# A change to a kernel

A Trainium2 kernel in raw Bass. Each change is traced through the code before it is run; then its result is given, and at the end why.

## The inputs

From the reference program:

~~~python
kernel_name = 'mk_xattn_ffn_d2_seqx_r8_0dfbd4'
~~~

The reference program's inputs, by name, type and shape:

~~~text
x: float32 [4, 256, 256]
ctx_2048: float32 [4, 256, 256]
L0_ffn_router_w: float32 [32, 256]
L0_ffn_router_b: float32 [32]
L0_ffn_gate_w: float32 [32, 192, 256]
L0_ffn_up_w: float32 [32, 192, 256]
L0_ffn_down_w: float32 [32, 256, 192]
L0_ffn_shared_gate_w: float32 [192, 256]
L0_ffn_shared_up_w: float32 [192, 256]
L0_ffn_shared_down_w: float32 [256, 192]
L1_xattn_gamma: float32 []
L1_ffn_gate_w: float32 [8, 256]
L1_ffn_w1: float32 [8, 176, 256]
L1_ffn_w2: float32 [8, 176, 256]
L1_ffn_w3: float32 [8, 256, 176]
L1_ffn_sw1: float32 [352, 256]
L1_ffn_sw2: float32 [352, 256]
L1_ffn_sw3: float32 [256, 352]
~~~

## The kernel

This version passes the check below. Parts that the changes do not touch are left out, as marked.

~~~python
from contextlib import ExitStack
import numpy as np
import concourse.bass as bass
from concourse import mybir
ALU = mybir.AluOpType
ACT = mybir.ActivationFunctionType
AX = mybir.AxisListType
F32 = mybir.dt.float32
F16 = mybir.dt.float16
BF16 = mybir.dt.bfloat16
I32 = mybir.dt.int32
U32 = mybir.dt.uint32
P = 128
BLOCK = 64
LN_EPS = 1e-5
FP8_MAX = 448.0
ACT_EPS = 1e-4
W_EPS = 1e-6
ROUTED_SCALE = 1.8
BUFS = 4
EARLY = 9
HEAD = 32
CHUNKS = 4
class Moe:
    def __init__(self, name, E, K, half, shared, n_tok):
        self.name, self.E, self.K, self.J, self.S = name, E, K, half, shared
        most = (n_tok * K + BLOCK * E - 1) // BLOCK
        self.tiles = -(-most // 2)
        self.full = n_tok * K // BLOCK
        self.blocks = 2 * self.tiles
        self.gu = 2 * 2 * 2 * half
def mk_xattn_ffn(nc, x, ctx, ctxT, router_w0, router_b0, w_gu0, w_dn0, gamma, router_w1, w_gu1, w_dn1, out):
    NT, _, H = x.shape
    C = H // P
    n_tok = NT * P
    NB = ctx.shape[0]
    HPT = P // HEAD
    nheads = NT * HPT
    SCALE = float(HEAD) ** -0.5
    L0 = Moe("m0", router_w0.shape[2], 4, w_dn0.shape[0], 1, n_tok)
    L1 = Moe("m1", router_w1.shape[2], 2, w_dn1.shape[0], 2, n_tok)
    for L in (L0, L1):
        L.stride = L.gu + 2 * H
    L0.known, L1.known = NT // 2, NT - 2
    with ExitStack() as es:
        def sb(name, shape, dt=F32):
            return es.enter_context(nc.sbuf_tensor(name, shape, dt))
        def sem(name):
            return es.enter_context(nc.semaphore(name))
        bank = [es.enter_context(nc.psum_tensor(f"bank{i}", [P, 512], F32)) for i in range(8)]
        W_COLS = (L0.S + L0.E) * L0.stride
        arena = sb("arena", [P, W_COLS])
        x_sb = sb("x_sb", [P, NT, H])
        xn = sb("xn", [P, NT, H])
        ident = sb("ident", [P, P])
        ident16 = sb("ident16", [P, P], BF16)
        tri2 = sb("tri2", [P, 2, P], BF16)
# ... lines 58 to 92 left out
        def routed(name, shape_of, dt=F32, rows=P):
            flat = sb(name, [rows, max(int(np.prod(shape_of(L))) for L in (L0, L1))], dt)
            for L in (L0, L1):
                shape = shape_of(L)
                v = flat[:, 0:int(np.prod(shape))]
                small[L.name][name] = v.rearrange("p (t k) -> p t k", t=shape[0]) if len(shape) == 2 else v
# ... lines 99 to 116 left out
        def part(at, cols):
            return arena[:, at:at + cols], at + cols
        LATE = 5
# ... lines 120 to 132 left out
        RS = {}
        for L, at in ((L0, late0), (L1, L1_SCRATCH_AT)):
# ... lines 135 to 154 left out
        _, at = part(at, (L1.S + L1.E) * L1.stride)
# ... lines 156 to 168 left out
        WIDE = L1.S * 2 * L1.J
# ... lines 170 to 177 left out
        def held_rows(n):
            return min(WIDE - held_units[n][1] * P, P)
# ... lines 180 to 183 left out
        for L in (L0, L1):
# ... lines 185 to 187 left out
        xn_d = {L.name: nc.dram_tensor(L.name + "_xn", (n_tok, H), F32, kind="Internal").ap() for L in (L0, L1)}
        homes = (n_tok + 1) * max(L0.K, L1.K)
        ys_d = {L.name: nc.dram_tensor(L.name + "_ys", (homes + L.tiles * P, H), F32, kind="Internal").ap() for L in (L0, L1)}
# ... lines 191 to 195 left out
        w_shared, w_early, w_late, w1_in = sem("w_shared"), sem("w_early"), sem("w_late"), sem("w1_in")
# ... lines 197 to 199 left out
        amc_ready, amcT_done, diag_ready, amb_done = (sem(n) for n in ("amc_ready", "amcT_done", "diag_ready", "amb_done"))
        rin_ready, xs_ready, wq_ready, wf_ready, xf_ready, xq_ready, xqT_done, xqT_sb, xp_done, x1_ready = (
            sem(n) for n in ("rin_ready", "xs_ready", "wq_ready", "wf_ready", "xf_ready", "xq_ready", "xqT_done", "xqT_sb", "xp_done", "x1_ready"))
        rows_home = [sem(f"rows_home{i}") for i in range(4)]
        def returned(L, t):
            return rows_home[t % 4], 16 * ((0 if L is L0 else NT // 4) + t // 4 + 1)
        routed_once = {n: sem(f"routing_{n}") for n in "mask counts ntiles starts cmp owner tokens table_e table".split()}
        M = {}
        for L in (L0, L1):
# ... lines 209 to 212 left out
            m["y_stored"] = [sem(f"{L.name}_y_stored{i}") for i in range(BUFS)]
            m.update(routed_once, nth=1 if L is L0 else 2)
            M[L.name] = m
            if L is L1:
                continue
            m["early"] = {n: sem(f"{L.name}_early_{n}") for n in
                          "g_done evacuated h_ready ht_done hT_copied d_done y_copied added".split()}
            m["after"] = {n: sem(f"{L.name}_after_{n}") for n in
# ... lines 221 to 236 left out
        every = {"m0": [(i, t) for i in range(L0.S) for t in range(NT)], "m1": []}
        n_early = {"m0": 4, "m1": 0}
        assert max(n_early.values()) <= BUFS
        n_mid = {"m0": 1, "m1": 0}
        early_work = {n: every[n][:n_early[n]] for n in every}
        last_work = {"m0": every["m0"][n_early["m0"] + n_mid["m0"]:], "m1": []}
        after_work = {n: every[n][n_early[n]:len(every[n]) - len(last_work[n])] for n in every}
        def held_banks(n):
            return (4, 5) if n == 0 else (2 * (1 - n % 2), 2 * (1 - n % 2) + 1)
        def inverse_deviation(engine, link, tiles, scale):
# ... lines 247 to 251 left out
            for _ in range(3):
                link(engine.tensor_tensor(w, h, r, ALU.mult))
                link(engine.tensor_tensor(w, w, r, ALU.mult))
                if engine is nc.vector:
                    link(engine.scalar_tensor_tensor(out=r, in0=w, scalar=1.5, in1=r, op0=ALU.add, op1=ALU.mult))
                else:
                    link(engine.tensor_scalar(w, w, 1.5, None, ALU.add))
                    link(engine.tensor_tensor(r, w, r, ALU.mult))
        chains = [(-2, (1,), True, -1), (-1, (2,), True, 2), (2, (3,), True, 6), (6, (4,), True, 10), (10, (5,), True, 14),
                  (14, (6,), True, 18), (18, (7,), True, 22),
                  (20, (0, 1), False, 24), (23, (2, 3), False, 28), (27, (4, 5), False, 31)]
        @block.sync
        def _(sp):
# ... lines 265 to 267 left out
            def experts(L, a, b, w_gu, w_dn, done):
                w = arena[:, a * L.stride:b * L.stride].rearrange("p (e c) -> p e c", c=L.stride)
                sp.dma_start(w[:, :, 0:L.gu], w_gu[:, a:b, :]).then_inc(done, 16)
                sp.dma_start(w[0:L.J, :, L.gu:L.stride], w_dn[:, a:b, :]).then_inc(done, 16)
            def store_xn(L):
                m = M[L.name]
                if L is L1:
                    sp.wait_ge(m["xn_ready"], NT - 2)
                    sp.wait_ge(last_ready, 2)
                else:
                    sp.wait_ge(m["xn_ready"], NT)
                sp.dma_start(xn_d[L.name].rearrange("(t p) h -> p t h", p=P), xn[:]).then_inc(m["xn_stored"], 16)
            def shared_rows(L, s):
                m, t = M[L.name], last_work[L.name][s - L.tiles][1]
                sp.wait_ge(m["t_done"], s - BUFS + 1)
                sp.dma_start(xg[:, s % BUFS, :], xn_d[L.name][t * P:(t + 1) * P, :]).then_inc(m["rows_in"][s % BUFS], 16)
            def store_tiles(L):
                m = M[L.name]
                for s in range(L.tiles):
                    sp.wait_ge(m["y_copied"], s + 1)
                    if L.tiles - BUFS < s + 1 <= L.tiles - BUFS + len(last_work[L.name]):
                        shared_rows(L, s + BUFS)
                    if L is L0 and kv_free <= s + 1 < kv_free + 2 * NB:
                        b, second_half = divmod(s + 1 - kv_free, 2)
                        if second_half:
# ... lines 293 to 298 left out
            def rows_of_tokens(L):
                for t in range(NT):
                    if t >= 4:
                        sp.wait_ge(*returned(L, t - 4))
                    at = (t * P + 1) * L.K
                    sp.dma_start(back_rows[L.name][:, t], ys_d[L.name][at:at + P * L.K, :].rearrange(
                        "(p k) h -> p k h", k=L.K)).then_inc(returned(L, t)[0], 16)
# ... lines 306 to 314 left out
            experts(L0, n0 - LATE, n0 - last, w_gu0, w_dn0, w_late)
            sp.wait_ge(M["m0"]["early"]["g_done"], n_early["m0"])
            sp.wait_ge(M["m0"]["after"]["g_done"], n_mid["m0"])
            experts(L0, n0 - last, n0, w_gu0, w_dn0, w_late)
# ... lines 319 to 350 left out
        def _(pool):
            step = [0]
            def link(ins):
                step[0] += 1
                ins.then_inc(pool_step, 1)
                pool.wait_ge(pool_step, step[0])
            link(nc.gpsimd.memset(ident[:], 0.0))
            link(nc.gpsimd.memset(ident16[:], 0.0))
            link(nc.gpsimd.memset(ones16[:], 1.0))
            link(nc.gpsimd.memset(ones32[:], 1.0))
            for i in (ident, ident16):
                nc.gpsimd.affine_select(out=i[:], in_=i[:], compare_op=ALU.not_equal, fill=1.0, base=0,
                                        pattern=[[-1, P]], channel_multiplier=1).then_inc(consts, 1)
# ... lines 364 to 367 left out
            for buf, pattern, rows in ((iota16, [[1, P]], 0), (iota_e, [[1, L0.E]], 0), (thr, [[BLOCK, n_tok // BLOCK]], 0),
                                       (spare, [[P, L0.tiles]], 1), (tokid, [[P, NT]], 1)):
                ins = nc.gpsimd.iota(buf[:], pattern, base=1 if buf is tokid else homes if buf is spare else 0, channel_multiplier=rows,
                                     allow_small_or_imprecise_dtypes=True)
                if buf is thr:
                    link(ins)
                    ins = nc.gpsimd.memset(thr[:, 0:1], -1.0)
                ins.then_inc(consts, 1)
            def early_shared(L):
                q, work = M[L.name]["early"], early_work[L.name]
                for n in range(len(work)):
                    pool.wait_ge(q["evacuated"], n + 1)
                    if n >= 2:
                        pool.wait_ge(q["ht_done"], n - 1)
                    nc.gpsimd.tensor_tensor(hh[:, n % 2, 0:2 * L.J], sg[:, n % 2, 0:2 * L.J], up[:, n % 2, 0:2 * L.J],
                                            ALU.mult).then_inc(q["h_ready"], 1)
            def early_add(L, n):
                q, t = M[L.name]["early"], early_work[L.name][n][1]
                pool.wait_ge(q["y_copied"], n + 1)
                nc.gpsimd.tensor_tensor(x_sb[:, t, :], x_sb[:, t, :], ysb[:, n, :], ALU.add).then_inc(q["added"], 1)
            def gathers(L):
# ... lines 389 to 392 left out
                def home(s):
                    pool.wait_ge(m["y_copied"], s + 1)
                    nc.gpsimd.indirect_dma_start(
                        out=ys_d[L.name], out_offset=bass.IndirectOffsetOnAxis(ap=dest[:, s:s + 1], axis=0),
                        in_=ysb[:, s % BUFS, :], in_offset=None).then_inc(m["y_stored"][s % BUFS], 16)
                for s in range(L.tiles):
                    b = s % BUFS
                    if s >= BUFS:
                        pool.wait_ge(m["t_done"], s - BUFS + 1)
                        if s - BUFS < n_early[L.name]:
                            early_add(L, s - BUFS)
                    nc.gpsimd.indirect_dma_start(
# ... lines 405 to 412 left out
            def deviations(i):
                _, tiles, asked, _ = chains[i]
                a, b = tiles[0], tiles[-1] + 1
                pool.wait_ge(stats_ready, i + 1)
                inverse_deviation(nc.gpsimd, link, tiles, SCALE if asked else 1.0)
                link(nc.gpsimd.tensor_tensor(nmr[:, a:b], mv[:, a:b, 0], rstd[:, a:b], ALU.mult))
                nc.gpsimd.tensor_scalar(nmr[:, a:b], nmr[:, a:b], -1.0, None, ALU.mult).then_inc(rstd_ready, 1)
# ... lines 420 to 425 left out
        def _(act):
            act.dma_start(v_c.rearrange("p (b k n) -> p b k n", b=NB, k=C),
                          ctxT.rearrange("b (k p) n -> p b k n", p=P)).then_inc(ctxT_in, 16)
            act.dma_start(rw0[:], router_w0).then_inc(small_in, 16)
            act.dma_start(rb0[:], router_b0.to_broadcast([P, L0.E])).then_inc(small_in, 16)
            act.dma_start(rw1[:], router_w1).then_inc(small_in, 16)
            act.dma_start(gamma_sb[:], gamma.to_broadcast([P, 1])).then_inc(small_in, 16)
            def normalise(t, done):
                nc.scalar.activation(xn[:, t, :], x_sb[:, t, :], ACT.Identity, bias=nmr[:, t:t + 1],
                                     scale=rstd[:, t:t + 1]).then_inc(done, 1)
            act.wait_ge(ln_ready, 1)
            for t in range(NT):
                normalise(t, ln1_done)
            def scaled(block_of, scale, done):
                nc.scalar.activation(block_of, block_of, ACT.Copy, scale=scale).then_inc(done, 1)
            for i in range(2):
                act.wait_ge(rin_ready, i + 1)
                for a in range(8 * i, 8 * i + 8):
                    scaled(v_x[:, a * P:(a + 1) * P], rin_x[:, a:a + 1], xs_ready)
            act.wait_ge(wq_ready, 1)
            for a in range(16):
                scaled(v_c[:, a * P:(a + 1) * P], safe_c[:, a:a + 1], wf_ready)
            for i in range(2):
                act.wait_ge(xq_ready, i + 1)
                for a in range(8 * i, 8 * i + 8):
                    scaled(v_x[:, a * P:(a + 1) * P], amx[:, a:a + 1], xf_ready)
                for j in range(2):
                    act.wait_ge(xqT_done, 2 * i + j + 1)
                    nc.scalar.activation(xqT[i][:, 2 * j:2 * j + 2].rearrange("p t k m -> p (t k m)"), bank[j][:],
                                         ACT.Copy).then_inc(xqT_sb, 1)
            def router_copies(L, pairs):
                m = M[L.name]
                for i in pairs:
                    act.wait_ge(m["rt_T"], i + 1)
                    nc.scalar.activation(RS[L.name]["xT"][:, 2 * i:2 * i + 2].rearrange("p t c m -> p (t c m)"),
                                         bank[i % 2][:], ACT.Copy).then_inc(m["rt_Tsb"], 1)
            def hT_out(L, q, n):
                act.wait_ge(q["ht_done"], n + 1)
                if n >= 2:
                    act.wait_ge(q["d_done"], n - 1)
                nc.scalar.activation(hT[0:L.J, n % 2].rearrange("p a m -> p (a m)"), bank[6][0:L.J, 0:2 * P],
                                     ACT.Copy).then_inc(q["hT_copied"], 1)
            def early_shared(L, start=0, end=None):
                q, J2, N = M[L.name]["early"], 2 * L.J, len(early_work[L.name])
                for n in range(start, N + 1 if end is None else end):
                    if n >= 1:
                        hT_out(L, q, n - 1)
                    if n < N:
                        act.wait_ge(q["g_done"], n + 1)
                        if n >= 2:
                            act.wait_ge(q["h_ready"], n - 1)
                        nc.scalar.activation(sg[:, n % 2, 0:J2], bank[4 + n % 2][:, 0:J2], ACT.Silu)
                        nc.scalar.activation(up[:, n % 2, 0:J2], bank[4 + n % 2][:, J2:2 * J2],
                                             ACT.Copy).then_inc(q["evacuated"], 1)
                    if L is L0 and n == 0:
                        act.wait_ge(M["m0"]["exp_in"], 1)
                        nc.scalar.activation(small["m0"]["rw"][:], small["m0"]["rw"][:],
                                             ACT.Exp).then_inc(M["m0"]["exp_out"], 1)
                    if n >= 1:
                        act.wait_ge(q["d_done"], n)
                        nc.scalar.activation(ysb[:, n - 1, :], bank[7][:, 0:H], ACT.Copy).then_inc(q["y_copied"], 1)
            def after_shared(L, a, b):
                q, J2 = M[L.name]["after"], 2 * L.J
                for n in range(a, b + 1):
                    if n > a:
                        hT_out(L, q, n - 1)
                    if n < b:
                        act.wait_ge(q["g_done"], n + 1)
                        if n >= 2:
                            act.wait_ge(q["h_ready"], n - 1)
                        nc.scalar.activation(sg[:, n % 2, 0:J2], bank[4 + n % 2][:, 0:J2],
                                             ACT.Silu).then_inc(q["evacuated"], 1)
            def tiles(L):
                m, d = M[L.name], small[L.name]
                top = (L.S + L.E - 1) * L.stride
                def gu_second(s):
                    off = act.value_load(d["etab"][0:1, 2 * s + 1:2 * s + 2], min_val=0, max_val=top)
                    if s >= 2:
                        act.wait_ge(m["g_done"], s - 1)
                    if L is L0 and s == late_tile:
                        act.wait_ge(w_late, 64)
                    nc.scalar.activation(second[L.name][0][:, s % 2, :], arena[:, bass.ds(off, L.gu)],
                                         ACT.Copy).then_inc(m["gu_second"], 1)
                def xT_copy(s):
                    act.wait_ge(m["t_done"], s + 1)
                    if s >= 2:
                        act.wait_ge(m["g_done"], s - 1)
                    nc.scalar.activation(xT[:, s % 2].rearrange("p c m -> p (c m)"), bank[s % 2][:, 0:H],
                                         ACT.Copy).then_inc(m["xT_copied"], 1)
                act.wait_ge(m["xn_stored"], 16)
                act.wait_ge(m["table_e"], m["nth"])
                gu_second(0)
                xT_copy(0)
                every_tile = L.tiles + len(last_work[L.name])
                for s in range(every_tile):
                    if s + 1 < L.tiles:
                        gu_second(s + 1)
                    if s + 1 < every_tile:
                        xT_copy(s + 1)
                    act.wait_ge(m["g_done"], s + 1)
                    if s >= 2:
                        act.wait_ge(m["h_ready"], s - 1)
                    nc.scalar.activation(sg[:, s % 2, 0:2 * L.J], bank[2 + s % 2][:, 0:2 * L.J],
                                         ACT.Silu).then_inc(m["sg_ready"], 1)
            for i in range(2):
                act.wait_ge(ln_ready, i + 2)
# ... lines 532 to 538 left out
            def softmax_exp(g):
                act.wait_ge(nm_ready, g + 1)
                if g >= 4:
                    act.wait_ge(tp_done, g - 3)
                t, h = divmod(g, HPT)
                if t >= 2:
                    act.wait_ge(inv_ready, t - 1)
                for q in range(2):
                    nc.scalar.activation(pr_sb[:, g % 4, q, :], bank[g % 4][:, q * H:(q + 1) * H], ACT.Exp,
                                         bias=nm[:, g % 4, q:q + 1],
                                         accum_out=sum_sb[:, t % 2, q, h:h + 1]).then_inc(p_raw, 1)
            def pT_copy(g):
                act.wait_ge(tp_done, g + 1)
                if g >= 2 * HPT:
                    act.wait_ge(av_done, g // HPT - 1)
                nc.scalar.activation(pT_sb[:, g % (2 * HPT)].rearrange("p k q -> p (k q)"), bank[4 + g % 2][:],
                                     ACT.Copy).then_inc(pT_ready, 1)
# ... lines 556 to 561 left out
            for g in range(nheads):
# ... lines 563 to 567 left out
                for i, (_, tiles_of, asked, turn) in enumerate(chains):
                    if asked and turn == g:
                        act.wait_ge(rstd_ready, i + 1)
                        for t in tiles_of:
# ... lines 572 to 577 left out
            def held_gate(n):
                act.wait_ge(held_g, n + 1)
                if n >= 2:
                    act.wait_ge(held_m, n - 1)
                r = held_rows(n)
                nc.scalar.activation(held_sg[0:r, n % 2, :], bank[held_banks(n)[0]][0:r, :], ACT.Silu).then_inc(held_s, 1)
# ... lines 584 to 589 left out
        def _(dve):
            step = [0]
            def link(ins):
                step[0] += 1
                ins.then_inc(dve_step, 1)
                dve.wait_ge(dve_step, step[0])
            V = nc.vector
            def statistics(tiles, arrived=None):
                for t in tiles:
                    if arrived is not None and t % 2 == 0:
                        dve.wait_ge(arrived[t // 2], 16)
                    ins = V.bn_stats(st[:, t, :], x_sb[:, t, :])
                link(ins)
                for t in tiles:
                    ins = V.bn_aggr(mv[:, t, :], st[:, t, :])
                return ins
            def normalise(tiles, done=None):
                for t in tiles:
                    ins = V.tensor_scalar(xn[:, t, :], x_sb[:, t, :], mv[:, t, 0:1], rstd[:, t:t + 1],
                                          ALU.subtract, ALU.mult)
                    if done is not None:
                        ins.then_inc(done, 1)
                return ins
            def layernorm(tiles, done=None):
                link(statistics(tiles))
                inverse_deviation(V, link, tiles, 1.0)
                return normalise(tiles, done)
            def power_of_two(c, v):
                link(V.tensor_scalar(c.bitcast(I32), v.bitcast(I32), 0x7F800000, None, ALU.bitwise_and))
                return V.tensor_scalar(c, c, 2.0 ** -6, 1.5 * 2.0 ** 20, ALU.max, ALU.mult)
            link(statistics(range(NT // 2), batch_in))
            dve.wait_ge(ctxT_in, 16)
            ctx16 = v_c.rearrange("p (a n) -> p a n", n=P)
            V.tensor_reduce(amc[:], ctx16, AX.X, ALU.max, apply_absolute_value=True).then_inc(amc_ready, 1)
            link(statistics(range(NT // 2, NT), batch_in))
            dve.wait_ge(consts, 9)
            dve.wait_ge(amcT_done, 1)
            link(V.tensor_reduce(col16[0:16, :], bank[2][0:16, 0:P], AX.X, ALU.max))
            V.tensor_scalar(diag[0:16, :], ident[0:16, 0:16], col16[0:16, :], None, ALU.mult).then_inc(diag_ready, 1)
            def negated_means(a, b, done):
                V.scalar_tensor_tensor(out=nmr[:, a:b], in0=mv[:, a:b, 0], scalar=-1.0, in1=rstd[:, a:b],
                                       op0=ALU.mult, op1=ALU.mult).then_inc(done, 1)
# ... lines 632 to 641 left out
            for i in range(2):
                a, b = 8 * i, 8 * i + 8
                dve.wait_ge(ln1_done, NT // 2 * (i + 1))
                link(V.tensor_reduce(amx[:, a:b], xn16[:, a:b], AX.X, ALU.max, apply_absolute_value=True))
                link(V.tensor_scalar(amx[:, a:b], amx[:, a:b], ACT_EPS, None, ALU.max))
                link(V.reciprocal(rin_x[:, a:b], amx[:, a:b]))
# ... lines 648 to 653 left out
            for i in range(2):
                v, c = v_x[:, i * n:(i + 1) * n], c_x[:, i * n:(i + 1) * n]
                dve.wait_ge(xs_ready, 8 * (i + 1))
                link(power_of_two(c, v))
                link(V.tensor_tensor(v, v, c, ALU.add))
# ... lines 659 to 675 left out
            def routing(L):
                m, d, r = M[L.name], small[L.name], RS[L.name]
                E, K = L.E, L.K
                if L is L0:
                    dve.wait_ge(small_in, 64)
                cut = L.known
                for a, b, held in ((0, cut, bank[2]), (cut, NT, bank[3])):
                    n, lg = b - a, held[:, 0:NT * E].rearrange("p (t e) -> p t e", t=NT)
                    dve.wait_ge(m["logits"], b)
                    if L is L0:
                        link(V.tensor_tensor(d["lg"][:, a:b, :], lg[:, a:b, :],
                                             rb0[:].unsqueeze(1).broadcast_to([P, n, E]), ALU.add))
# ... lines 688 to 701 left out
                V.tensor_tensor(d["rw"][:], d["top"][:, :, 0:K], d["top"][:, :, 0:1].broadcast_to([P, NT, K]),
                                ALU.subtract).then_inc(m["exp_in"], 1)
                if L is L1:
                    V.tensor_tensor(d["lg"][:], d["lg"][:], d["top"][:, :, 0:1].broadcast_to([P, NT, E]),
                                    ALU.subtract).then_inc(m["exp_in"], 1)
# ... lines 707 to 762 left out
            def tiles(L, between=None):
# ... lines 764 to 766 left out
                def dn_second(s):
                    off = dve.value_load(d["etab"][0:1, 2 * s + 1:2 * s + 2], min_val=0, max_val=top)
                    if s >= 1:
                        dve.wait_ge(m["d_done"], s)
                    if L is L0 and s == late_tile:
                        dve.wait_ge(w_late, 64)
                    V.tensor_copy(second[L.name][1], arena[0:L.J, bass.ds(off + L.gu, 2 * H)]).then_inc(m["dn_second"], 1)
                def ht_copy(s):
                    dve.wait_ge(m["ht_done"], s + 1)
                    if s >= 2:
                        dve.wait_ge(m["d_done"], s - 1)
                    V.tensor_copy(hT[0:L.J, s % 2].rearrange("p a m -> p (a m)"),
                                  bank[4 + s % 2][0:L.J, 0:2 * P]).then_inc(m["hT_copied"], 1)
                def y_copy(s):
                    dve.wait_ge(m["d_done"], s + 1)
                    if s >= L.tiles:
                        t = last_work[L.name][s - L.tiles][1]
                        V.tensor_tensor(x_sb[:, t, :], x_sb[:, t, :], bank[6 + s % 2][:, 0:H],
                                        ALU.add).then_inc(m["y_copied"], 1)
                        return
                    if s >= BUFS:
                        dve.wait_ge(m["y_stored"][s % BUFS], 16 * (s // BUFS))
                    elif s < n_early[L.name]:
                        dve.wait_ge(m["early"]["added"], s + 1)
                    V.tensor_copy(ysb[:, s % BUFS, :], bank[6 + s % 2][:, 0:H]).then_inc(m["y_copied"], 1)
                dve.wait_ge(m["xn_stored"], 16)
# ... lines 793 to 795 left out
                for s in range(every_tile):
# ... lines 797 to 805 left out
                    if s < L.tiles:
                        dn_second(s)
                    if between is not None and s in between:
                        between[s]()
                ht_copy(every_tile - 1)
                y_copy(every_tile - 1)
            def combine(L, t):
                m, d, rows = M[L.name], small[L.name], back_rows[L.name]
                dve.wait_ge(*returned(L, t))
                for k in range(L.K):
                    ins = V.scalar_tensor_tensor(out=x_sb[:, t, :], in0=rows[:, t, k, :], scalar=d["rw"][:, t, k:k + 1],
                                                 in1=x_sb[:, t, :], op0=ALU.mult, op1=ALU.add)
                    if k < L.K - 1:
                        link(ins)
                return ins
# ... lines 821 to 825 left out
            def routed_shares():
                d = small["m0"]
                dve.wait_ge(M["m0"]["exp_out"], 1)
                link(V.tensor_reduce(d["s2"][:], d["rw"][:], AX.X, ALU.add))
                link(V.reciprocal(d["s2"][:], d["s2"][:]))
                link(V.tensor_scalar(d["s2"][:], d["s2"][:], ROUTED_SCALE, None, ALU.mult))
                link(V.tensor_tensor(d["rw"][:], d["rw"][:], d["s2"][:].unsqueeze(2).broadcast_to([P, NT, L0.K]), ALU.mult))
# ... lines 833 to 836 left out
            def head_max(g):
                dve.wait_ge(s_done, g + 1)
                if g >= 4:
                    dve.wait_ge(p_raw, 2 * g - 6)
                V.tensor_reduce(nm[:, g % 4, :], bank[g % 4][:].rearrange("p (q k) -> p q k", q=2),
                                AX.X, ALU.max, negate=True).then_inc(nm_ready, 1)
            def head_inverses(t):
                dve.wait_ge(p_raw, 2 * HPT * (t + 1))
                if t >= 2:
                    dve.wait_ge(av_done, t - 1)
                V.reciprocal(inv_sb[:, t % 2], sum_sb[:, t % 2]).then_inc(inv_ready, 1)
            def tile_out(t):
                dve.wait_ge(av_done, t + 1)
                V.tensor_scalar(att_sb, bank[6 + t % 2][:, 0:H], gamma_sb[:], None, ALU.mult).then_inc(att_raw, 1)
                dve.wait_ge(att_raw, t + 1)
                V.tensor_tensor(att_sb, att_sb, bank[6 + t % 2][:, H:2 * H], ALU.mult).then_inc(att_ready, 1)
                dve.wait_ge(att_ready, t + 1)
                V.tensor_tensor(x_sb[:, t, :], x_sb[:, t, :], att_sb, ALU.add).then_inc(x3_ready, 1)
            def take(t, half=None):
                if half != 1:
                    dve.wait_ge(*returned(L0, t))
                for k in range(L0.K) if half is None else range(half * 2, half * 2 + 2):
                    V.scalar_tensor_tensor(out=x_sb[:, t, :], in0=back_rows["m0"][:, t, k, :],
                                           scalar=small["m0"]["rw"][:, t, k:k + 1], in1=x_sb[:, t, :],
                                           op0=ALU.mult, op1=ALU.add).then_inc(x2_ready, 1)
                    dve.wait_ge(x2_ready, t * L0.K + k + 1)
            dve.wait_ge(M["m0"]["y_copied"], end)
            def queries(tiles):
                link(statistics(tiles))
                inverse_deviation(V, link, tiles, SCALE)
                negated_means(tiles[0], tiles[-1] + 1, chain_ready)
# ... lines 868 to 875 left out
            for g in range(nheads):
                t, h = divmod(g + 12, HPT)
                if t < NT and h == 0:
                    take(t, 0)
                elif t < NT and h == 2:
                    take(t, 1)
                if g % HPT == 2:
                    head_inverses(g // HPT)
                for i, (given, tiles_of, asked, turn) in enumerate(chains):
                    if given == g:
                        statistics(tiles_of).then_inc(stats_ready, 1)
                    if turn == g and not asked:
                        dve.wait_ge(rstd_ready, i + 1)
                        normalise(tiles_of, M["m1"]["xn_ready"])
                if g + 4 < nheads:
                    head_max(g + 4)
                if g % HPT == 2 and g > HPT:
                    t = g // HPT - 1
                    tile_out(t)
                    dve.wait_ge(x3_ready, t + 1)
            tile_out(NT - 1)
            dve.wait_ge(x3_ready, NT)
            layernorm([NT - 2, NT - 1], last_ready)
            routing(L1)
            def held_up(n):
                r = held_rows(n)
                dve.wait_ge(held_s, n + 1)
                V.tensor_tensor(held_h[0:r, n, :], held_sg[0:r, n % 2, :], bank[held_banks(n)[1]][0:r, :],
                                ALU.mult).then_inc(held_m, 1)
            def held_add(t, done, count, sums):
                dve.wait_ge(held_y, count)
                V.tensor_tensor(x_sb[:, t, :], x_sb[:, t, :], sums, ALU.add).then_inc(done, 1)
            held_up(0)
            for t in range(4):
                held_add(t, held_added, 2 * (t // 2) + 2, bank[6 + t // 2][:, t % 2 * H:(t % 2 + 1) * H])
            dve.wait_ge(w1_in, w1_all)
            tiles(L1)
            d = small["m1"]
            dve.wait_ge(M["m1"]["exp_out"], 2)
            link(V.tensor_reduce(d["s2"][:], d["lg"][:], AX.X, ALU.add))
            link(V.reciprocal(d["s2"][:], d["s2"][:]))
            link(V.tensor_tensor(d["rw"][:], d["rw"][:], d["s2"][:].unsqueeze(2).broadcast_to([P, NT, L1.K]), ALU.mult))
            dve.wait_ge(held_added, 4)
            takes = {2: range(4), 3: (4, 5), 4: (6, 7)}
            for n in range(1, len(held_units)):
                held_up(n)
                if n == 3:
                    for t in range(4):
                        held_add(t, out_ready, 4 + t + 1, bank[4 + t][:, 0:H])
                for t in takes.get(n, ()):
                    link(combine(L1, t))
            for t in range(4, NT):
                held_add(t, out_ready, 4 + t + 1, bank[t][:, 0:H])
        @block.tensor
        def _(pe):
            T = nc.tensor
            pe.wait_ge(consts, 9)
            pe.wait_ge(amc_ready, 1)
            T.transpose(bank[2][0:16, 0:P], amc[:], ident[:]).then_inc(amcT_done, 1)
            pe.wait_ge(diag_ready, 1)
            T.matmul(bank[3][:, 0:16], ones32[0:16, :], diag[0:16, :], start=True, stop=True).then_inc(amb_done, 1)
            def turn_quantised(pair):
                pe.wait_ge(xf_ready, 4 * (pair + 1))
                if pair >= 2:
                    pe.wait_ge(xqT_sb, pair - 1)
                for a in range(4):
                    ins = T.transpose(bank[pair % 2][:, a * P:(a + 1) * P], v_x[:, (4 * pair + a) * P:(4 * pair + a + 1) * P],
                                      ident[:])
                ins.then_inc(xqT_done, 1)
            def project(pair):
                pe.wait_ge(xqT_sb, pair + 1)
                pe.wait_ge(wf_ready, 4 * (pair + 1))
                for t in (2 * pair, 2 * pair + 1):
                    if t >= 4:
                        pe.wait_ge(x1_ready, t - 3)
                    for k in range(C):
                        ins = T.matmul(bank[4 + t % 4][:, 0:H], xqT[t // 4][:, t % 4, k, :], w_q[:, pair, k, :],
                                       start=(k == 0), stop=(k == C - 1))
                    ins.then_inc(xp_done, 1)
            turn_quantised(0)
            turn_quantised(1)
            project(0)
            turn_quantised(2)
            project(1)
            turn_quantised(3)
            project(2)
            project(3)
            def shared_steps(L, part, a, b, start, end):
                q = M[L.name][part]
                work = (early_work if part == "early" else after_work)[L.name]
                J2 = 2 * L.J
                for n in range(start, end):
                    if n > a:
                        pe.wait_ge(q["h_ready"], n)
                        if n >= 2:
                            pe.wait_ge(q["hT_copied"], n - 1)
                        for h in range(2):
                            ins = T.transpose(bank[6][0:L.J, h * P:(h + 1) * P], hh[:, (n - 1) % 2, h * L.J:(h + 1) * L.J],
                                              ident[:])
                        ins.then_inc(q["ht_done"], 1)
                    if n < b:
                        i, t = work[n]
                        if n >= 2:
                            pe.wait_ge(q["evacuated"], n - 1)
                            pe.wait_ge(q["h_ready"], n - 1)
                        for c in range(C):
                            at = i * L.stride + c * 2 * J2
                            ins = T.matmul(bank[4 + n % 2][:, 0:2 * J2], RS[L.name]["xT"][:, t, c, :],
                                           arena[:, at:at + 2 * J2], start=(c == 0), stop=(c == C - 1))
                        ins.then_inc(q["g_done"], 1)
                    if n > a:
                        pe.wait_ge(q["hT_copied"], n)
                        if n >= 2:
                            pe.wait_ge(q["y_copied" if part == "early" else "added"], n - 1)
                        elif part == "after":
                            pe.wait_ge(M[L.name]["early"]["y_copied"], n_early[L.name])
                        for h in range(2):
                            at = work[n - 1][0] * L.stride + L.gu + h * H
                            ins = T.matmul(bank[7][:, 0:H], hT[0:L.J, (n - 1) % 2, h, :], arena[0:L.J, at:at + H],
                                           start=(h == 0), stop=(h == 1))
                        ins.then_inc(q["d_done"], 1)
            def turn_rows(L, i):
                m = M[L.name]
                if L is L1 and i == NT // 2 - 1:
                    pe.wait_ge(last_ready, 2)
                else:
                    pe.wait_ge(m["xn_ready"], 2 * i + 2)
                if i >= 2:
                    pe.wait_ge(m["rt_Tsb"], i - 1)
                for t in (2 * i, 2 * i + 1):
                    for c in range(C):
                        at = ((t % 2) * C + c) * P
                        ins = T.transpose(bank[i % 2][:, at:at + P], xn[:, t, c * P:(c + 1) * P], ident[:])
                ins.then_inc(m["rt_T"], 1)
            def held_product(n, up, c):
                half, q = held_units[n]
                r, at = held_rows(n), c * 2 * WIDE + up * WIDE + q * P
                return T.matmul(bank[held_banks(n)[up]][0:r, :], arena[:, at:at + r], RS["m1"]["xT"][:, 4 * half:4 * half + 4, c, :],
                                start=(c == 0), stop=(c == C - 1))
            def held_gate_up(n):
                if n >= 3:
                    pe.wait_ge(held_m, n - 1)
                for up in range(2):
                    for c in range(C):
                        ins = held_product(n, up, c)
                ins.then_inc(held_g, 1)
            def held_down(n, i, out, start, stop):
                q, r = held_units[n][1], held_rows(n)
                ins = T.matmul(out, held_h[0:r, n, i * P:(i + 1) * P], arena[0:r, held_dn + q * H:held_dn + (q + 1) * H],
                               start=start, stop=stop)
                if stop:
                    ins.then_inc(held_y, 1)
            def routing(L, rw, w_in, turned=0):
                m, d, r = M[L.name], small[L.name], RS[L.name]
                E, K = L.E, L.K
                for i in range(turned, 2):
                    turn_rows(L, i)
                for i in range(NT // 2):
                    if L is L0 and i == 2:
                        turn_rows(L, 2)
                        turn_rows(L, 3)
                    elif L is L1 and i == 1:
                        turn_rows(L, 2)
                    elif L is L1 and i == 3:
                        pe.wait_ge(*w_in)
                        held_product(0, 0, 0)
                        turn_rows(L, 3)
                    pe.wait_ge(m["rt_Tsb"], i + 1)
                    for t in (2 * i, 2 * i + 1):
                        o = bank[2 if t < L.known else 3][:, t * E:(t + 1) * E]
                        for c in range(C):
                            ins = T.matmul(o, r["xT"][:, t, c, :], rw[:, c, :], start=(c == 0), stop=(c == C - 1))
                        ins.then_inc(m["logits"], 1)
                N = n_early[L.name]
                pe.wait_ge(*w_in)
                if L is L0:
                    shared_steps(L, "early", 0, N, 0, 1)
                else:
                    pe.wait_ge(att_ready, NT)
                pe.wait_ge(m["mask"], m["nth"])
                for t in range(NT):
                    ins = T.matmul(bank[3][0:E, 0:1], d["m16"][:, t, :], ones16[:, 0:1], start=(t == 0), stop=(t == NT - 1))
                ins.then_inc(m["counts"], 1)
                T.matmul(bank[2][:, 0:NT * E], tri16[:], d["m16"][:].rearrange("p t e -> p (t e)"), start=True, stop=False,
                         skip_group_check=True)
                for t in range(NT - 1):
                    n = NT - 1 - t
                    T.matmul(bank[2][:, (t + 1) * E:NT * E], ones16[:],
                             d["m16"][:, t:t + 1, :].broadcast_to([P, n, E]), start=False, stop=False,
                             skip_group_check=True)
                pe.wait_ge(m["ntiles"], m["nth"])
                T.matmul(bank[3][0:E, 8:9], d["ntr"][0:E, 1, :], ones16[0:E, 0:1], start=True, stop=True)
                T.matmul(bank[2][:, 0:NT * E], ones16[0:E, :], d["ntr"][0:E, 0:1, :].broadcast_to([E, NT, E]), start=False,
                         stop=True, skip_group_check=True).then_inc(m["starts"], 1)
                pe.wait_ge(m["cmp"], m["nth"])
                T.matmul(bank[1][0:1, 0:L.blocks], ones16[0:E, 0:1], d["cmp"][0:E, :], start=True,
                         stop=True).then_inc(m["owner"], 1)
                if L is L0:
                    shared_steps(L, "early", 0, N, 1, N + 1)
                else:
                    held_product(0, 0, 1)
                    held_product(0, 1, 0)
                    held_product(0, 1, 1).then_inc(held_g, 1)
                for a in range(NT * K):
                    if a % (NT * K // CHUNKS) == 0:
                        pe.wait_ge(m["onehots"], a // (NT * K // CHUNKS) + 1)
                    ins = T.matmul(bank[0][:, 0:L.tiles], r["pos1"][:, a, :], r["tok1"][:, a, :], start=(a == 0),
                                   stop=(a == NT * K - 1))
                ins.then_inc(m["tokens"], 1)
                for k in range(1, K):
                    for t in range(NT):
                        ins = T.matmul(bank[3][:, 256 + (k - 1) * L.tiles:256 + k * L.tiles], r["pos1"][:, t * K + k, :],
                                       r["til1"][:, t * K + k, :], start=(t == 0), stop=(t == NT - 1))
                ins.then_inc(kth_done, 1)
                if L is L0:
                    shared_steps(L, "after", 0, n_mid[L.name], 0, n_mid[L.name] + 1)
                else:
                    pe.wait_ge(held_m, 1)
                    for i in range(4):
                        held_down(0, i, bank[6 + i // 2][:, i % 2 * H:(i % 2 + 1) * H], True, True)
            def tiles(L):
                m, d = M[L.name], small[L.name]
                J2 = 2 * L.J
                top = (L.S + L.E - 1) * L.stride
                gu2, dn2 = second[L.name]
                pe.wait_ge(m["table_e"], m["nth"])
                def weights_of(s):
                    if s >= L.tiles:
                        return last_work[L.name][s - L.tiles][0] * L.stride
                    return pe.value_load(d["etab"][0:1, 2 * s:2 * s + 1], min_val=0, max_val=top)
                def turn_in(s):
                    if s < L.tiles:
                        pe.wait_ge(m["xg_in"][s % BUFS], 16 * (s // BUFS + 1))
                    else:
                        pe.wait_ge(m["rows_in"][s % BUFS], 16)
                    if s >= 2:
                        pe.wait_ge(m["xT_copied"], s - 1)
                    for c in range(C):
                        ins = T.transpose(bank[s % 2][:, c * P:(c + 1) * P], xg[:, s % BUFS, c * P:(c + 1) * P], ident[:])
                    ins.then_inc(m["t_done"], 1)
                def gate_up(s, c, off):
                    if s >= L.tiles:
                        at = off + c * 2 * J2
                        return T.matmul(bank[2 + s % 2][:, 0:2 * J2], xT[:, s % 2, c, :], arena[:, at:at + 2 * J2],
                                        start=(c == 0), stop=(c == C - 1))
                    cols = slice(c * 2 * J2, (c + 1) * 2 * J2)
                    T.matmul(bank[2 + s % 2][0:BLOCK, 0:2 * J2], xT[:, s % 2, c, 0:BLOCK],
                             arena[:, bass.ds(off + c * 2 * J2, 2 * J2)], start=(c == 0), stop=(c == C - 1),
                             tile_position=(0, 0))
                    return T.matmul(bank[2 + s % 2][BLOCK:P, 0:2 * J2], xT[:, s % 2, c, BLOCK:P], gu2[:, s % 2, cols],
                                    start=(c == 0), stop=(c == C - 1), tile_position=(0, BLOCK))
                def turn_h(s):
                    pe.wait_ge(m["h_ready"], s + 1)
                    if s >= 2:
                        pe.wait_ge(m["hT_copied"], s - 1)
                    for a in range(2):
                        ins = T.transpose(bank[4 + s % 2][0:L.J, a * P:(a + 1) * P], hh[:, s % 2, a * L.J:(a + 1) * L.J],
                                          ident[:])
                    ins.then_inc(m["ht_done"], 1)
                def down(s, off):
# ... lines 1136 to 1138 left out
                    if s >= 2:
                        pe.wait_ge(m["y_copied"], s - 1)
                    elif L is L1:
                        pe.wait_ge(held_added, 4)
                    for a in range(2):
# ... lines 1144 to 1157 left out
                for s in range(every_tile):
# ... lines 1159 to 1161 left out
                    if s >= 2:
                        pe.wait_ge(m["h_ready"], s - 1)
                    if L is L0 and s == late_tile:
                        pe.wait_ge(w_late, 64)
                    gate_up(s, 0, off)
# ... lines 1167 to 1171 left out
                    after = weights_of(s + 1) if s + 1 < every_tile else None
                    if s >= 1:
                        down(s - 1, before)
                    before, off = off, after
                turn_h(every_tile - 1)
                down(every_tile - 1, before)
            pe.wait_ge(small_in, 64)
            routing(L0, rw0, (w_shared, 32))
            pe.wait_ge(w_early, 32 * -(-(L0.E - LATE) // EARLY))
            pe.wait_ge(dest_ready, 1)
            tiles(L0)
            def scores(p):
                t = p // 2
                pe.wait_ge(kv_in[t // 2], 32)
                pe.wait_ge(q_ready, t + 1)
                if p >= 2:
                    pe.wait_ge(p_raw, 4 * (p - 1))
                for q in range(2):
                    for g in (2 * p, 2 * p + 1):
                        rows = slice(g % HPT * HEAD, (g % HPT + 1) * HEAD)
                        ins = T.matmul(bank[g % 4][:, q * H:(q + 1) * H], xn[rows, t, q * P:(q + 1) * P], k_sb[rows, t, :],
                                       start=True, stop=True, tile_position=(g % HPT * HEAD, 0))
                        if q == 1:
                            ins.then_inc(s_done, 1)
            def turn_p(g):
                pe.wait_ge(p_raw, 2 * g + 2)
                if g >= 2:
                    pe.wait_ge(pT_ready, g - 1)
                for k in range(2):
                    for q in range(2):
                        ins = T.transpose(bank[4 + g % 2][:, (2 * k + q) * P:(2 * k + q + 1) * P],
                                          pr_sb[:, g % 4, q, k * P:(k + 1) * P], ident[:])
                ins.then_inc(tp_done, 1)
            def inverses(t):
                pe.wait_ge(inv_ready, t + 1)
                if t >= 2:
                    pe.wait_ge(att_ready, t - 1)
                for q in range(2):
                    for h in range(HPT):
                        T.matmul(bank[6 + t % 2][h * HEAD:(h + 1) * HEAD, H + q * P:H + (q + 1) * P],
                                 inv_sb[:, t % 2, q, h:h + 1].broadcast_to([P, HEAD]), ident[:], start=True, stop=True,
                                 tile_position=(0, h * HEAD))
            def values(t):
                pe.wait_ge(pT_ready, HPT * (t + 1))
                for k in range(2):
                    for h in range(HPT):
                        rows = slice(h * HEAD, (h + 1) * HEAD)
                        at = (t % 2) * P + h * HEAD
                        ins = T.matmul(bank[6 + t % 2][rows, 0:H], vT[:, t // 2, k, at:at + HEAD], pT_sb[:, (HPT * t + h) % (2 * HPT), k, :],
                                 start=(k == 0), stop=(k == 1), tile_position=(0, h * HEAD))
                ins.then_inc(av_done, 1)
            def unread(n):
                for _ in range(n):
                    T.matmul(bank[5][:, 0:P], ident[:], ident[:], start=True, stop=True)
            unread(26)
            scores(0)
            scores(1)
            for p in range(nheads // 2):
                turn_p(2 * p)
                if p == 0:
                    unread(14)
                if p + 2 < nheads // 2:
                    scores(p + 2)
                elif p == nheads // 2 - 1:
                    pe.wait_ge(p_raw, 2 * (nheads - 3))
                    turn_rows(L1, 0)
                turn_p(2 * p + 1)
                if p % 2 == 1:
                    inverses(p // 2)
                elif p >= 2:
                    values(p // 2 - 1)
            pe.wait_ge(p_raw, 2 * (nheads - 2))
            values(NT - 1)
            turn_rows(L1, 1)
            routing(L1, rw1, (w1_in, w1_all), 2)
            pe.wait_ge(dest_ready, 2)
            tiles(L1)
            for n in (1, 2, 3):
                held_gate_up(n)
            pe.wait_ge(M["m1"]["y_copied"], L1.tiles)
            pe.wait_ge(held_m, 3)
            for i in range(4):
                for n in (1, 2):
                    held_down(n, i, bank[4 + i][:, 0:H], n == 1, n == 2)
            for n in (4, 5):
                held_gate_up(n)
            for n in (3, 4, 5):
                pe.wait_ge(held_m, n + 1)
                for i in range(4):
                    if n == 3:
                        pe.wait_ge(out_ready, i + 1)
                    held_down(n, i, bank[4 + i][:, 0:H], n == 3, n == 5)
def kernel(**inputs):
    import numpy as np
    import concourse.bacc as bacc
    from concourse.bass_utils import run_bass_kernel_spmd
    a = {k: np.asarray(v) for k, v in inputs.items()}
    def chunks(w):
        n, h = w.shape
        return np.ascontiguousarray(w.T.reshape(h // P, P, n).transpose(1, 0, 2))
    def experts(gate, up, down):
        e, i, h = gate.shape
        gu = np.concatenate([gate, up], axis=1).transpose(2, 0, 1).reshape(h // P, P, e, 2 * i).transpose(1, 2, 0, 3)
        dn = down.transpose(2, 0, 1).reshape(2, i // 2, e, h).transpose(1, 2, 0, 3)
        return np.ascontiguousarray(gu.reshape(P, e, -1)), np.ascontiguousarray(dn.reshape(i // 2, e, -1))
    def halves(w, i, axis):
        return np.stack(np.split(w, w.shape[axis] // i, axis=axis))
# ... lines 1279 to 1285 left out
    H = x.shape[2]
# ... lines 1287 to 1294 left out
    args = [nc.dram_tensor(n, v.shape, mybir.dt.from_np(v.dtype), kind="ExternalInput").ap() for n, v in arrays.items()]
    out = nc.dram_tensor("out", arrays["x"].shape, F32, kind="ExternalOutput").ap()
# ... lines 1297 to 1300 left out
~~~

## The check

Each version is built for the chip and then run in the instruction-level simulator with its race detector on. The run must end, and the outputs must be finite and agree with the reference within bounds. A version can fail by a data race, a semaphore race, a deadlock, NaN or inf, wrong values, a read of memory that it has not written, or a refusal by the build. The simulator fills memory that was never written with NaN and refuses most reads of bytes that still belong to an earlier tile.

## Change 1, to the kernel above

~~~diff
--- before.py
+++ after.py
@@ -477,7 +477,7 @@
                         nc.scalar.activation(sg[:, n % 2, 0:J2], bank[4 + n % 2][:, 0:J2], ACT.Silu)
                         nc.scalar.activation(up[:, n % 2, 0:J2], bank[4 + n % 2][:, J2:2 * J2],
                                              ACT.Copy).then_inc(q["evacuated"], 1)
-                    if L is L0 and n == 0:
+                    if L is L0 and n == 1:
                         act.wait_ge(M["m0"]["exp_in"], 1)
                         nc.scalar.activation(small["m0"]["rw"][:], small["m0"]["rw"][:],
                                              ACT.Exp).then_inc(M["m0"]["exp_out"], 1)
@@ -1032,6 +1032,8 @@
                     turn_rows(L, i)
                 for i in range(NT // 2):
                     if L is L0 and i == 2:
+                        pe.wait_ge(*w_in)
+                        shared_steps(L, "early", 0, n_early[L.name], 0, 1)
                         turn_rows(L, 2)
                         turn_rows(L, 3)
                     elif L is L1 and i == 1:
@@ -1049,7 +1051,7 @@
                 N = n_early[L.name]
                 pe.wait_ge(*w_in)
                 if L is L0:
-                    shared_steps(L, "early", 0, N, 0, 1)
+                    shared_steps(L, "early", 0, N, 1, 2)
                 else:
                     pe.wait_ge(att_ready, NT)
                 pe.wait_ge(m["mask"], m["nth"])
@@ -1071,7 +1073,7 @@
                 T.matmul(bank[1][0:1, 0:L.blocks], ones16[0:E, 0:1], d["cmp"][0:E, :], start=True,
                          stop=True).then_inc(m["owner"], 1)
                 if L is L0:
-                    shared_steps(L, "early", 0, N, 1, N + 1)
+                    shared_steps(L, "early", 0, N, 2, N + 1)
                 else:
                     held_product(0, 0, 1)
                     held_product(0, 1, 0)
~~~

### Trace

1. The diff, hunk by hunk.
 - ACT `early_shared`: the in-place Exp of `small["m0"]["rw"]`, with its `exp_in` wait and `exp_out` increment, moves from n == 0 to n == 1.
 - PE `routing`, i == 2, L0: adds a `w_shared` >= 32 wait and early step n = 0. It reads xT tile 0 and the shared weights, writes bank 4 and increments `g_done`.
 - PE after the logits: the range 0..1 becomes 1..2 (banks 6, 5, 7).
 - PE after `owner`: the range 1..5 becomes 2..5.

2. Is every step run once? `n_early` is 4, so N = 4. The calls cover n = 0, then 1, then 2, 3, 4. Gate products run for n = 0..3 and down products for n = 1..4. `g_done` ends at 4 and `d_done` at 4, as before.

3. Can the moved Exp block the mask? At n = 1 ACT runs `hT_out(0)` (`ht_done` >= 1), waits `g_done` >= 2, then waits `exp_in`. PE step 1 comes before its `mask` wait. It needs `h_ready` >= 1 from Pool, which follows `evacuated` = 1, and then `hT_copied` >= 1, which ACT gives before the Exp. DVE produces `exp_in` after the logits, all issued before PE step 1. No printed edge closes a cycle, and `routed_shares` still waits `exp_out` >= 1. The call sites of ACT `early_shared` are left out.

4. Are the operands of early step 0 ready? It multiplies `RS["m0"]["xT"][:, 0, c, :]`. The i = 0 and i = 1 trips waited `rt_Tsb` >= 1 and 2, so ACT's copy of tile 0 is complete. The added `w_shared` >= 32 covers two DMAs of 16 each. The SP lines before that load are left out; no printed wait ties it to a later PE instruction.

5. Who last used bank 4? `project` writes `bank[4 + t % 4]`, so bank 4 holds t = 0 and then t = 4. For t = 4 the PE waits `x1_ready` >= 1, which frees the bank from tile 0. For t = 7 it waits `x1_ready` >= 4. The consumer of the t = 4 projection signals `x1_ready` = 5; nothing in `project` waits for that value.

6. What did the old order supply? Step 0 followed `turn_rows(L, 2)` and `turn_rows(L, 3)`, which wait `xn_ready` >= 6 and >= 8. Normalising all eight tiles needs all eight x1 tiles, so the read of bank 4 for t = 4 was finished.

7. What does the new order supply? PE has passed `turn_rows(0)` with `xn_ready` >= 2, `turn_rows(1)` with `xn_ready` >= 4, `rt_Tsb` >= 2 and `w_shared` >= 32. The first three concern tiles 0..3. ACT's loop `for i in range(2): act.wait_ge(ln_ready, i + 2)` shows the second layer norm arriving in two portions. `L0.known = NT // 2` = 4 has the same split in the logits. Could the first portion follow the consumption of t = 4? The consumer and its order against the first `ln_ready` sit in lines 659 to 675, left out. The printed counts show only that tiles 0..3 must be consumed before four rows are ready.

8. If the halves are processed one after the other, step 0 starts with `start=(c == 0)` and writes all of bank 4, columns 0 to 4J, while the t = 4 projection may be unread. PE order protects only its own earlier write. The Trainium skill's PSUM page states that a TensorE write and another engine's access in one bank and quadrant collide, and that the hardware does not arbitrate. The values of t = 4 could also be overwritten. `w_shared` counts only DMA completion, and no printed line ties it to `x1_ready` = 5. This suspicion stays open on the printed lines, and the lost `xn_ready` >= 8 was its only visible closure.

9. Remaining places. Step 1 transposes into bank 6 and writes banks 5 and 7. It comes after `turn_rows(3)`, so `xn_ready` >= 8 closes tiles 5, 6 and 7. `turn_rows(2)` and `(3)` use banks 0 and 1 under `rt_Tsb` >= 1 and 2. The logits use banks 2 and 3. Step 2 waits `evacuated` >= 1, `h_ready` >= 1 and 2, `hT_copied` >= 1 and 2, and `y_copied` >= 1; ACT gives the last at n = 1 after the Exp. These counts close. The matmul operands are the same kinds as before, so legality is unchanged.

10. Weighing: the step counts and the Exp handshake hold. The exposed place is bank 4: step 0 now follows only the first-half waits, while tile 4's projection may still be in use. The two-portion layer norm makes an unordered read against a PE write likely, though the hidden DVE lines could have consumed all tiles first. The forecast is a data race on bank 4.

Verdict before the run: it fails with a data race (chance of passing: 36 in 100).

### Result

The version failed with a data race.

~~~text
PsumBankConflict: PSUM bank conflict (core 0): PE WRITE(bank4) and the earlier DVE READ(bank4) both use PSUM bank 4, partitions 0-31, and nothing orders them: the earlier instruction is DVE instruction #81 and engine PE is only synchronized with DVE instructions through #80.
Prior Instruction I-3137 : DVE TensorTensor wait:S[xp_done]>=5 out=[dt.float32@x_sb_set+1024:[[2048, 128], [1, 256]]] in=[dt.float32@x_sb_set+1024:[[2048, 128], [1, 256]], dt.float32@bank4_set:[[512, 128], [1, 256]]] op=AluOpType.add  update:S[x1_ready]++1
Current Instruction I-5653 :  PE Matmult wait:S[w_shared]>=32 out=[dt.float32@bank4_set:[[512, 128], [1, 384]]] in=[dt.float32@arena_set:[[42240, 128], [1, 384]], dt.float32@arena_set+39424:[[42240, 128], [1, 128]]] start_tensor_calc=True stop_tensor_calc=False tile_size=(128, 128) tile_position=(0, 0) 
~~~

## Trying a fix

Steps 5 to 8 of the trace already found this fault. Early step 0's PE WRITE(bank4) waits `w_shared` >= 32, while DVE instruction #81, which reads tile 4's projection after `xp_done` >= 5, is unordered against it. The repair must supply `x1_ready` >= 5 before that product.

~~~diff
--- before.py
+++ after.py
@@ -1034,4 +1034,5 @@
                     if L is L0 and i == 2:
                         pe.wait_ge(*w_in)
+                        pe.wait_ge(x1_ready, 5)
                         shared_steps(L, "early", 0, n_early[L.name], 0, 1)
                         turn_rows(L, 2)
~~~

DVE adds the projections in tile order, so `x1_ready` >= 5 includes the read of bank 4, and all projections are issued before this wait. Step 1 stays behind `turn_rows(L, 3)`, which covers banks 5 to 7. The remaining risk is a deadlock: step 1 now precedes the mask wait, and the places of the Pool and ACT `early_shared` calls are left out. That risk is real but likely the smaller one. Chance of passing: 73 in 100.

The patched version passed the check.

The run confirms that the wait cures the race and that the suspected deadlock does not occur; it was not run on a chip. The rest of change 1 stays. "The repair must supply `x1_ready` >= 5" is too strict: placing step 0 after `turn_rows(L, 2)` would also order it. "DVE adds the projections in tile order" rests on left-out lines, and so does the link from `xn_ready` >= 6 to tile 4's addition.

## Why change 1 failed

The deciding rule comes from the message and from the Trainium skill's PSUM page: two engines in one bank and quadrant need an order between them, and the hardware does not arbitrate. A chip whose timing overlaps the two gets a collision, and a write that lands first would destroy the projection. Before the change, `turn_rows(L, 2)` protected the bank: its `xn_ready` wait needed rows normalised from the finished `x_sb`.

The trace in hindsight. The forecast was right, and steps 5 to 8 decided it: bank 4, t = 4, the missing `x1_ready` of 5 and the lost `xn_ready` waits. Step 7 left the order of the DVE halves open because those lines are not printed; the message settles that nothing orders the read.

Step 8, "writes all of bank 4", is false: columns 0 to 4J are 384 of the bank's 512 columns by the message, and they still overlap the 256 read. Step 8, "the lost `xn_ready` >= 8 was its only visible closure", is false: `xn_ready` >= 6 in `turn_rows(L, 2)` already covers tile 4.

Step 3 left the ACT call sites open; the patched version, which keeps the moved Exp and the moved steps, passed the check.

To carry over. When PE work moves ahead of other PE work, list the waits that it no longer follows, and for each PSUM bank it writes find the last access by another engine, read or write, and the wait, direct or through a chain of other waits, that orders it before the PE write. A wait on a weight load orders nothing in the bank unless the load itself was issued behind a wait, direct or through a chain of other waits, or an explicit drain, that covers that access.
